# A change to a kernel

A Trainium2 kernel in raw Bass. Each change is traced through the code before it is run; then its result is given, and at the end why.

## The inputs

From the reference program:

~~~python
kernel_name = 'mk_flamingo_gated_d2_seqx_r8_ba0e2f'
~~~

The reference program's inputs, by name, type and shape:

~~~text
x: float32 [8, 56, 128]
ctx_1024: float32 [8, 1500, 128]
g_xattn: float32 [2]
g_ffn: float32 [2]
L0_ffn_w_q: float32 [128, 1024]
L0_ffn_keys: float32 [8, 32, 2, 64]
L0_ffn_w_down: float32 [8192, 128]
L0_ffn_w_up: float32 [8192, 128]
L1_xattn_Wq: float32 [128, 128]
L1_xattn_bq: float32 [128]
L1_xattn_Wk: float32 [128, 128]
L1_xattn_bk: float32 [128]
L1_xattn_Wv: float32 [128, 128]
L1_xattn_bv: float32 [128]
L1_xattn_Wo: float32 [128, 128]
L1_xattn_bo: float32 [128]
L1_ffn_W_router: float32 [128, 8]
L1_ffn_b_router: float32 [8]
L1_ffn_W1: float32 [8, 128, 512]
L1_ffn_b1: float32 [8, 512]
L1_ffn_W2: float32 [8, 512, 128]
L1_ffn_b2: float32 [8, 128]
~~~

## The kernel

This version passes the check below. Parts that the changes do not touch are left out, as marked.

~~~python
from contextlib import ExitStack
import concourse.bass as bass
from concourse import mybir
ALU = mybir.AluOpType
ACT = mybir.ActivationFunctionType
AX_X = mybir.AxisListType.X
F32 = mybir.dt.float32
BF16 = mybir.dt.bfloat16
F16 = mybir.dt.float16
I32 = mybir.dt.int32
U32 = mybir.dt.uint32
P = 128
# ... lines 13 to 16 left out
def build_gated_layers(nc, x_T, ctx_T, ctx_nat, g_xattn, g_ffn, weights, fold_w, w_tab, W1, W2, out):
    NB, NJ, D = out.shape
    NI = ctx_T.shape[1] // NB
    TOK = NB * NJ
    LB = P // NB
    C = 100
    NS = NI // C
    assert NS * C == NI and NS < LB and D == P
    BS = LB * (NJ + NS - 2)
    assert NI <= 2048
    STEPS = NJ + NS - 1
    PADJ = NS - 1
    JW = NJ + PADJ
    SLOT = C + 1
# ... lines 31 to 33 left out
    PIECE = 500
    NPIECE = NI // PIECE
# ... lines 36 to 40 left out
    TB = 5
# ... lines 42 to 44 left out
    STORES = 8
    DT_STEPS = PIECE // C
    NHK, NK = 8, 32
    FOLD = fold_w.shape[1] // 3 * 2
    NH = 16
    DH = D // NH
    HQ = NH * NJ
    NCH = -(-NI // P)
    VT, VTW = NH // 2, 2 * DH + 1
    VW = VT * VTW
    UNITS = NH // 2 * NPIECE
    PRODUCTS = ((0, 0), (1, 0), (2, 0), (0, 2), (0, 1), (1, 1))
    NPR = len(PRODUCTS) * 2 * DH
    KPIECE = 375
    KPB = NI // KPIECE
    NKP = NB * KPB
# ... lines 61 to 67 left out
    assert all(DUE[b * NCH + MAXROW_AT - 1] >= (b + 1) * UNITS for b in range(NB - 1))
    NE, F = W1.shape[0], W1.shape[2]
    FC = F // P
    TT = TOK // 4
# ... lines 72 to 78 stand in the diff
    FIRST_HOP_GROUP, LOOSE = 3, 4
    item = lambda n: n + (n >= 2)
    NITEMS = VG + 1
# ... lines 82 to 86 left out
    with ExitStack() as ctx:
        def sb(name, shape, dt=F32):
            return ctx.enter_context(nc.sbuf_tensor(name, shape, dt))
        def sem(name):
            return ctx.enter_context(nc.semaphore(name))
        banks = ctx.enter_context(nc.psum_tensor("banks", [P, 8, 512], F32))
        ps = [banks[:, i, :] for i in range(8)]
        ctxT = sb("ctxT", [P, NB * NI])
        N_DIST, N_NAT, N_JUMP, N_R = NB * BS + P, 4 * NS * D, NJ * C, (STEPS + 1) * SLOT
        arena = sb("arena", [P, N_DIST + N_NAT + N_JUMP + N_R])
# ... lines 97 to 100 left out
        N_B = TB * C
        NVALS = NCH * NB * VW + 32
# ... lines 103 to 112 left out
        o_fold = NVALS + 6 * HQ
# ... lines 114 to 118 left out
        R = arena[:, o_R:]
# ... lines 120 to 129 left out
        def later(rows, n, dt=F32):
# ... lines 131 to 145 left out
        ident = sb("ident", [P, P])
# ... lines 147 to 152 left out
        Wk_sb, cols = weight(D), weight(3)
        Wq_sb, Wv_sb = weight(D), weight(D)
        WoAB = weight(2 * D).rearrange("p (a d) -> p a d", a=2)
# ... lines 156 to 161 stand in the diff
        blk = sb("blk", [P, P])
        first = sb("first", [P, NB])
# ... lines 164 to 170 left out
        rowc2 = sb("rowc2", [C, NS])
        rowc21 = sb("rowc21", [C, NS])
# ... lines 173 to 175 left out
        ZW = STEPS + 1
        zt = mring[:, 0:NB * ZW].rearrange("p (b j) -> p b j", b=NB)
        hit_at = mring[:, NB * ZW:NB * ZW + 2 * SLOT]
# ... lines 179 to 186 stand in the diff
        Am = work[0:C, o_am:o_am + A_RING * 2 * NJ].rearrange("c (a n) -> c a n", a=A_RING)
        g4 = sb("g4", [P, 4])
        gt = sb("gt", [P, 4])
        x_tok = sb("x_tok", [TT, 4, D])
        xT = sb("xT", [P, TOK])
# ... lines 192 to 194 left out
        xnT = sb("xnT", [P, TOK])
# ... lines 196 to 211 left out
        gath = arena[0:TT, o_kp:o_kp + 4 * NHK * 2 * D].rearrange("p (t h d) -> p t h d", t=4, h=NHK)
# ... lines 213 to 215 left out
        KPW = NH // 2 * NI // 2
        kp_words = [ctxT[:, 0:KPW], ctxT[:, KPW:2 * KPW], arena[:, o_kp:o_kp + KPW]]
        KP = [w.bitcast(BF16).rearrange("p (m i) -> p m i", m=NH // 2) for w in kp_words]
        assert o_kp + 4 * NHK * 2 * D <= o_R + N_R and KPW <= 4 * NHK * 2 * D
        QP = arena[:, o_att + 2 * HQ:o_att + 6 * HQ].bitcast(BF16).rearrange(
            "p (m b n) -> p m b n", m=NH // 2, b=NB)
# ... lines 222 to 224 left out
        QS = later(P, 3 * 2 * TOK, BF16).rearrange("p (x n) -> p x n", x=3)
# ... lines 226 to 230 left out
        both = arena[:, o_att + 6 * HQ:o_att + 6 * HQ + 8 * NJ]
        assert o_att + 6 * HQ + 8 * NJ <= N_DIST + N_NAT + N_JUMP + N_R
        o_pick = o_att + 6 * HQ + 8 * NJ
        picks = arena[:, o_pick:o_pick + NH // 2 * 3 * NPR // 2].bitcast(BF16).rearrange(
            "p (m x n) -> p m x n", m=NH // 2, x=3)
# ... lines 236 to 238 left out
        OAB = QS.rearrange("p x n -> p (x n)").bitcast(F32)[:, 0:2 * TOK].rearrange("p (a n) -> p a n", a=2)
# ... lines 240 to 295 left out
        s_ex = sem("rows_summed")
        s_u = sem("sums_copied")
        s_uT = sem("sums_transposed")
# ... lines 299 to 301 left out
        s_tabs = sem("attention_tables_step")
# ... lines 303 to 306 left out
        s_kd = [sem(f"key_parts_stored{r}") for r in range(STORES)]
        s_kpl = [[sem(f"key_parts_loaded{r}_{half}") for half in range(2)] for r in range(3)]
        s_am = sem("path_starts_ready")
        s_pm = sem("path_masks_ready")
        s_qs = sem("queries_split")
# ... lines 312 to 318 stand in the diff
        s_xnk = sem("tokens_transposed")
        s_xnc = sem("tokens_copied")
        s_sim = sem("similarities_ready")
        s_picked = sem("similarities_used")
        s_idx = sem("experts_chosen")
# ... lines 324 to 327 left out
        s_up = sem("expert_rows_scaled")
        s_oT = sem("memory_output_transposed")
# ... lines 330 to 332 left out
        s_vp = sem("values_projected")
        s_vc = sem("values_copied")
        s_kp = sem("keys_projected")
        s_q = sem("queries_projected")
        s_q4 = sem("queries_of_heads_ready")
# ... lines 338 to 367 left out
        def piece(a, u):
            n, g = u // PAIRS, u % PAIRS
            return a.rearrange("p (b i) -> p b i", b=NB)[:, 2 * g:2 * g + 2, n * PIECE:(n + 1) * PIECE]
        def rises_of(k):
            o = N_B - C if k == NCODES - 1 else 0
            return rises[:, o:o + CODES[k][1] * C]
# ... lines 374 to 381 stand in the diff
            sp.dma_start(xT[:, :], x_T[:, :]).then_inc(s_x, 16)
# ... lines 383 to 388 stand in the diff
                sp.dma_start(key_parts[n // KPB, :, :, i:i + KPIECE].rearrange("x p i -> p x i"),
                             kq[n % STORES]).then_inc(s_kd[n % STORES], 16)
            for n in range(NKP):
                store_keys(n)
                if n == 4:
                    sp.wait_ge(s_turn, UN)
# ... lines 395 to 405 left out
            def load_key_parts(b):
                for c, (kx, _) in enumerate(PRODUCTS):
                    if b < 2 and c >= 2:
                        sp.wait_ge(s_kpl[b][c % 2], 16 * (c // 2))
                    sp.dma_start(KP[b % 3][c:NPR:len(PRODUCTS), :, :],
                                 key_parts[b, kx].rearrange("(m r) i -> r m i", r=2 * DH)
                                 ).then_inc(s_kpl[b % 3][c % 2], 16)
# ... lines 413 to 423 stand in the diff
            sp.wait_ge(s_s2, NCH * (NB - NB % 3))
            sp.dma_start(W1s, W1.rearrange("e d f -> d e f")).then_inc(s_w12, 16)
            sp.dma_start(W2s, W2.rearrange("e (c p) d -> p (e c) d", p=P)).then_inc(s_w12, 16)
            sp.wait_ge(s_fc, 1)
            sp.dma_start(out.rearrange("b j d -> (b j) d").rearrange("(t p) d -> p t d", t=4),
                         x_tok[:, :, :]).then_inc(s_out, 16)
            sp.wait_ge(s_out, 16)
        @block.gpsimd
        def _(pool):
            n = 0
            def done(ins):
# ... lines 435 to 440 stand in the diff
            done(nc.gpsimd.memset(blk[:, :], 1.0))
            done(nc.gpsimd.iota(twice[:, :], [[1, 2 * SLOT]], base=-int(OFF), channel_multiplier=0,
                                allow_small_or_imprecise_dtypes=True))
            done(nc.gpsimd.iota(rowc2[:, :], [[2 * SLOT, NS]], base=2 - int(OFF), channel_multiplier=2,
# ... lines 445 to 457 left out
            s_t = s_tabs
            done2 = lambda ins: ins.then_inc(s_t, 1)
# ... lines 460 to 471 left out
            for r in range(STORES):
                pool.wait_ge(s_kd[r], 16 * len(range(r, NKP, STORES)))
# ... lines 474 to 476 left out
            pool.wait_ge(s_eb, 1)
# ... lines 478 to 488 stand in the diff
            done2(nc.gpsimd.affine_select(out=identb, in_=identb, compare_op=ALU.not_equal, fill=1.0, base=0,
                                          pattern=[[-1, P]], channel_multiplier=1))
            pool.wait_ge(s_vp, item(2))
            nc.gpsimd.memset(picks, 0.0).then_inc(s_picks, 1)
            pool.wait_ge(s_picks, 1)
            own = ident[:, :].rearrange("p (m r) -> p m r", r=G)
            for c, (_, qx) in enumerate(PRODUCTS):
                nc.gpsimd.tensor_copy(picks[:, :, qx, c::len(PRODUCTS)], own).then_inc(s_picks, 1)
            for t in range(4):
                pool.wait_ge(s_idx, t + 1)
                for h in range(NHK):
                    c = t * NHK + h
# ... lines 501 to 518 stand in the diff
            for part in range(3):
# ... lines 520 to 526 stand in the diff
                steps += 1
# ... lines 528 to 547 left out
        def _(act):
# ... lines 549 to 594 left out
            def values_copied(n):
                b, i = n // (NCH // 4), n % (NCH // 4)
                if 4 * n == split:
                    act.wait_ge(s_vz, 5)
                act.wait_ge(s_vp, item(n) + 1)
                tail = NI - (NCH - 1) * P if i == NCH // 4 - 1 else P
                for r, c0, c1 in ((P, 0, 4),) if tail == P else ((P, 0, 3), (tail, 3, 4)):
                    dst = vals[0:r, (b * NCH + 4 * i + c0) * VW:(b * NCH + 4 * i + c1) * VW].rearrange(
                        "p (c g w) -> p c g w", g=VT, w=VTW)
                    last = nc.scalar.activation(
                        dst[:, :, :, 0:2 * DH],
                        ps[item(n) % 2][0:r, c0 * D:c1 * D].rearrange("p (c g w) -> p c g w", g=VT, w=2 * DH),
                        ACT.Copy)
                last.then_inc(s_vc, 1)
# ... lines 609 to 636 left out
            for n in range(NKP, NKP + 2):
                key_step(n)
            act.wait_ge(s_small, 32)
            nc.scalar.activation(gt[:, :], g4[:, :], ACT.Tanh).then_inc(s_gate, 1)
# ... lines 641 to 653 stand in the diff
                for par in range(2):
                    nc.scalar.activation(U[64 * par:64 * par + NJ, g, :], ps[SUM_BANK[g]][64 * par:64 * par + NJ, 0:D],
                                         ACT.Copy).then_inc(s_u, 1)
            def deviation(k):
                lo, hi = LN_COLS[k]
                act.wait_ge(s_var, k + 2)
                nc.scalar.activation(rstd[:, lo:hi], ps[LN_BANK[k]][:, lo:hi], ACT.Sqrt, bias=epsc[:, 0:1]
# ... lines 661 to 667 stand in the diff
            def up(t):
                act.wait_ge(s_coef, t + 1)
                for h in range(NHK):
                    nc.scalar.activation(gath[:, t, h, D:], gath[:, t, h, D:], ACT.Copy, scale=hcol[:, t, h:h + 1]
                                         ).then_inc(s_up, 1)
            def queries(t):
                lo, hi = TILE_COLS[t]
                act.wait_ge(s_q, t + 1)
# ... lines 676 to 682 stand in the diff
                for p in range(NH // 4):
# ... lines 684 to 713 stand in the diff
            def head_sums(b):
# ... lines 715 to 724 left out
            for b in range(NB):
                for c in range(NCH):
# ... lines 727 to 729 left out
                    rows = min(P, NI - c * P)
# ... lines 731 to 733 left out
                    nc.scalar.activation(
                        Pt[0:rows, g % 2, :].rearrange("p (a n) -> p a n", a=2),
                        banks[0:rows, 2 + 2 * (g % 2):4 + 2 * (g % 2), 0:HQ // 2], ACT.Exp,
                        scale=float(DH) ** -0.5).then_inc(s_exp, 1)
# ... lines 738 to 772 left out
        def _(ve):
# ... lines 774 to 810 left out
            def centre(k):
                lo, hi = LN_COLS[k]
                ve.wait_ge(s_mean, k + 2)
                link(nc.vector.tensor_tensor(xc[:, lo:hi], xT[:, lo:hi], ps[LN_BANK[k]][:, lo:hi], ALU.subtract))
                nc.vector.tensor_tensor(xsq[:, lo:hi], xc[:, lo:hi], xc[:, lo:hi], ALU.mult).then_inc(s_cen, 1)
            def scale(k):
                lo, hi = LN_COLS[k]
                ve.wait_ge(s_std, k + 2)
                link(nc.vector.reciprocal(rstd[:, lo:hi], rstd[:, lo:hi]))
                nc.vector.tensor_tensor(xnT[:, lo:hi], xc[:, lo:hi], rstd[:, lo:hi], ALU.mult).then_inc(s_xn, 1)
# ... lines 821 to 842 left out
            def d2_of(u):
# ... lines 844 to 847 left out
                nc.vector.tensor_scalar(sd[:, u % D_RING, :], ps[4 + u % 2][:, 0:PIECE], bbc[:, g:g + 1], 0.0,
                                        ALU.add, ALU.max).then_inc(s_d2, 1)
# ... lines 850 to 872 stand in the diff
                    ve.wait_ge(s_sim, t + 1)
                    sims = ps[7][0:TT, :].rearrange("p (g k) -> p g k", k=NK)
                    eq = prod[0:TT, 0:2 * NHK * NK]
# ... lines 876 to 889 left out
                def down(t):
                    ve.wait_ge(s_xnc, t + 1)
                    ve.wait_ge(s_gath[t], 16 * NHK)
                    link(nc.vector.tensor_tensor(pr, gath[:, t, :, 0:D], x_tok[:, t, :].unsqueeze(1).broadcast_to(
                        [TT, NHK, D]), ALU.mult))
                def dots(t):
                    nc.vector.tensor_reduce(hcol[:, t, :], pr, AX_X, ALU.add).then_inc(s_hcol, 1)
                    ve.wait_ge(s_hcol, t + 1)
                def coefficients(t):
                    ve.wait_ge(s_gelu, t + 1)
                    nc.vector.tensor_tensor(hcol[:, t, :], hcol[:, t, :], score[:, t, :], ALU.mult).then_inc(s_coef, 1)
# ... lines 901 to 907 stand in the diff
                    ve.wait_ge(s_q4, t + 1)
                    lo, hi = 4 * NJ * t, 4 * NJ * (t + 1)
                    q, parts = Qm[:, lo:hi], QS[:, :, lo:hi]
                    link(nc.vector.tensor_copy(parts[:, 0, :], q))
# ... lines 912 to 972 stand in the diff
                nc.vector.tensor_reduce(mx3[:, b % 2, u // NPIECE, u % NPIECE:u % NPIECE + 1],
                                        ps[score_bank(k)][0:2 * NJ, 0:PIECE], AX_X, ALU.max).then_inc(s_mx, 1)
            def attention_layer():
                def split_maxima(b, step):
                    if step == 0:
                        ve.wait_ge(s_mx, UNITS * (b + 1))
# ... lines 979 to 1052 left out
            def expert_layer():
# ... lines 1054 to 1083 left out
                for e in range(NE):
# ... lines 1085 to 1087 left out
                    ins = nc.vector.scalar_tensor_tensor(
# ... lines 1089 to 1178 left out
        def _(pe):
            def mean_of(k):
                lo, hi = LN_COLS[k]
                nc.tensor.matmul(ps[LN_BANK[k]][:, lo:hi], meanw[:, :], xT[:, lo:hi], start=True, stop=True
                                 ).then_inc(s_mean, 1)
            def variance_of(k):
                lo, hi = LN_COLS[k]
                pe.wait_ge(s_cen, k + 3)
                nc.tensor.matmul(ps[LN_BANK[k]][:, lo:hi], meanw[:, :], xsq[:, lo:hi], start=True, stop=True
                                 ).then_inc(s_var, 1)
            def dots(u):
                n, g = u // PAIRS, u % PAIRS
                pe.wait_ge(s_ctx[u], 16)
                if u < 2:
                    pe.wait_ge(s_xm, u + 1)
                else:
                    pe.wait_ge(s_d2, u - 1)
                for h in range(2):
                    nc.tensor.matmul(ps[4 + u % 2][h * J64:(h + 1) * J64, 0:PIECE], xm2[:, 2 * g + h, :],
                                     piece(ctxT, u)[:, h, :], start=True, stop=False, skip_group_check=True)
                pe.wait_ge(s_sq, u + 1)
                for h in range(2):
                    last = nc.tensor.matmul(ps[4 + u % 2][h * J64:(h + 1) * J64, 0:PIECE], ones[:, 0:J64],
                                            sqT[:, u % SQ_RING, h, :], start=False, stop=True,
                                            skip_group_check=True)
                last.then_inc(s_dot, 1)
# ... lines 1205 to 1320 left out
            for half in range(2):
                last = nc.tensor.matmul(ps[4 + half][0:C, 0:NB // 2 * ZW], ones[:, 0:C],
                                        zt[:, half * NB // 2:(half + 1) * NB // 2, :].rearrange("p b j -> p (b j)"),
                                        start=True, stop=True)
            last.then_inc(s_eb, 1)
            def sums(g, slabs):
                for s in slabs:
                    if s == 0:
                        pe.wait_ge(s_nat2[2 * g], 16)
# ... lines 1330 to 1349 stand in the diff
                if t == 0:
                    pe.wait_ge(s_vc, 3)
                else:
                    pe.wait_ge(s_idx, t)
# ... lines 1354 to 1403 stand in the diff
                for half in range(2):
                    last = nc.tensor.matmul(ps[1][:, lo:hi], WoAB[:, half, :], OAB[:, half, lo:hi],
                                            start=(half == 0), stop=(half == 1))
                last.then_inc(s_wo, 1)
            def row_scores(b, u):
                k = b * UNITS + u
                if u == 0:
                    for half in range(2):
# ... lines 1412 to 1424 stand in the diff
                if b >= 2:
                    pe.wait_ge(s_ob, b - 1)
                for pair in range(NH // 2):
                    last = nc.tensor.transpose(maxrows[b % 2][:, pair, :], npart[:, pair, :],
                                               identb[0:2 * NJ, 0:2 * NJ])
                last.then_inc(s_nmt, 1)
            def weigh_values(g):
                b, c = g // NCH, g % NCH
                rows = min(P, NI - c * P)
# ... lines 1434 to 1436 left out
                for t in range(VT):
                    q, o = 32 * (t % 4), (t // 4) * 2 * NJ
                    v0 = (g * VT + t) * VTW
                    last = nc.tensor.matmul(ps[6 + b % 2][q:q + 32, o:o + 2 * NJ], vals[0:rows, v0:v0 + 32],
                                            Pt[0:rows, g % 2, 2 * t * NJ:2 * (t + 1) * NJ],
# ... lines 1442 to 1477 stand in the diff
                    if g >= 2:
                        pe.wait_ge(s_exp, g - 1)
                    units = [(1 + k // UNITS, k % UNITS) for k in range(DUE[g - 1] if g else 0, DUE[g])]
                    for m in range(NH // 2):
                        if m % 4 == 0 and len(units) > 1:
                            row_scores(*units.pop(0))
# ... lines 1484 to 1491 stand in the diff
                    if g >= 1:
# ... lines 1493 to 1562 left out
def laid_weights(inputs, np):
# ... lines 1564 to 1569 left out
    NE = v("ffn_b2").shape[0]
# ... lines 1571 to 1604 left out
~~~

## The check

Each version is built for the chip and then run in the instruction-level simulator with its race detector on. The run must end, and the outputs must be finite and agree with the reference within bounds. A version can fail by a data race, a semaphore race, a deadlock, NaN or inf, wrong values, a read of memory that it has not written, or a refusal by the build. The simulator fills memory that was never written with NaN and refuses most reads of bytes that still belong to an earlier tile.

## Change 1, to the kernel above

~~~diff
--- before.py
+++ after.py
@@ -72,7 +72,8 @@
     CUT = 3 * TT
     TILE_COLS = tuple((t * TT, (t + 1) * TT) for t in range(4))
     LN_COLS = ((0, TOK),) + 2 * TILE_COLS + ((0, CUT), (CUT, TOK))
-    LN_BANK = (0,) + 4 * (6,) + 4 * (0,) + (0, 3)
+    LN_BANK = (0, 6, 3, 2, 6) + 2 * (0, 5) + (0, 3)
+    QR_BANK = (1, 2, 6, 7)
     ATT = 9
     VG = NCH // 4 * NB
     VALUES_IN = {NTB - 2: range(2), NTB - 1: range(2, 3)}
@@ -156,6 +157,10 @@
         bvAB, Wr, b1s, b2s, brB = weight(2), weight(W1.shape[0]), weight(NE * F // P), weight(NE), weight(NE)[0:TT, :]
         assert at == weights.shape[1]
         key_parts = nc.dram_tensor("key_parts", (NB, 3, P, NI), BF16, kind="Internal").ap()
+        ones_row = nc.dram_tensor("ones_row", (NH // 2, NI), BF16, kind="Internal").ap()
+        ONE_P = 16
+        ones_src = arena[0:ONE_P, N_DIST:N_DIST + NH // 2 * NI // 2 // ONE_P]
+        assert NH // 2 * NI // 2 // ONE_P <= N_B
         G = 2 * DH
         meanw = sb("meanw", [P, P])
         ones = sb("ones", [P, P])
@@ -179,8 +184,13 @@
         EB = work[0:C, 6 * N_B:6 * N_B + NB * ZW].rearrange("c (b j) -> c b j", b=NB)
         assert NB * ZW + 2 * SLOT <= 2 * N_B and NB * ZW <= 2 * N_B
         o_pm = o_kp + 3 * NW - o_R
-        assert o_pm + 2 * NS * 2 * NJ <= N_R
-        Pm = R[0:C, o_pm:o_pm + 2 * NS * 2 * NJ].rearrange("c (r s n) -> c r s n", r=2, s=NS)
+        Pm = R[0:C, o_pm:o_pm + NS * 2 * NJ].rearrange("c (s n) -> c s n", s=NS)
+        A3_RING = 5
+        o_a3 = o_pm + NS * 2 * NJ
+        assert o_a3 + A3_RING * 6 * NJ <= N_R
+        Am3 = R[0:C, o_a3:o_a3 + A3_RING * 6 * NJ].rearrange("c (r n) -> c r n", r=A3_RING)
+        Pm3 = arena[0:C, NVALS:NVALS + NS * 6 * NJ].rearrange("c (s n) -> c s n", s=NS)
+        assert NVALS + NS * 6 * NJ <= o_fold
         U = work[:, 8 * N_B:8 * N_B + NB // 2 * D].rearrange("p (t d) -> p t d", d=D)
         o_am = 8 * N_B + NB // 2 * D
         A_RING = 8
@@ -312,7 +322,9 @@
         s_ql = sem("query_parts_laid")
         s_qpa = sem("query_parts_copied_by_act")
         s_picks = sem("row_picks_ready")
-        s_one = sem("ones_rows_ready")
+        s_ones = sem("ones_filled")
+        s_oned = sem("ones_stored")
+        s_one = [sem(f"ones_rows_loaded{r}") for r in range(3)]
         s_wqT = sem("memory_query_weights_loaded")
         s_vz = sem("value_tiles_filled")
         s_xr = sem("hidden_state_updated")
@@ -374,8 +386,8 @@
         def left_of(k):
             return left_last[:, :] if k == NCODES - 1 else left[k % 2][:, 0:CODES[k][1] * C]
         R_slot = lambda k, n, lo, cnt: view(R[:, :], [[SLOT, n], [1, cnt]], k * SLOT + lo)
-        score_bank = lambda k: 3 + k % 3 if k < UNITS else k % 2
-        score_ring = lambda k: 3 if k < UNITS else 2
+        score_bank = lambda k: 3 + k % 2 if k < UNITS else k % 2
+        score_ring = lambda k: 2
         block = ctx.enter_context(nc.Block())
         @block.sync
         def _(sp):
@@ -383,6 +395,9 @@
             for u in range(UN):
                 sp.dma_start(piece(ctxT, u), piece(ctx_T, u)).then_inc(s_ctx[u], 16)
             sp.dma_start(wts[:, :], weights[:, :]).then_inc(s_w, 16)
+            sp.wait_ge(s_ones, 1)
+            sp.dma_start(ones_row.rearrange("m i -> (m i)").rearrange("(p w) -> p w", p=ONE_P), ones_src.bitcast(BF16)
+                         ).then_inc(s_oned, 16)
             def store_keys(n):
                 sp.wait_ge(s_kx[2], n + 1)
                 i = n % KPB * KPIECE
@@ -413,11 +428,18 @@
             for r in range(STORES):
                 sp.wait_ge(s_kd[r], 16 * len(range(r, NKP, STORES)))
             sp.wait_ge(s_ex, NB // 2)
+            def load_ones(r):
+                sp.dma_start(KP[r][NPR:NPR + 3, :, :], ones_row.unsqueeze(0).broadcast_to([3, NH // 2, NI])
+                             ).then_inc(s_one[r], 16)
+            sp.wait_ge(s_oned, 16)
             load_key_parts(0)
+            load_ones(0)
             sp.wait_ge(s_vp, NITEMS)
             load_key_parts(1)
+            load_ones(1)
             sp.wait_ge(s_oT, 4)
             load_key_parts(2)
+            load_ones(2)
             for b in range(3, NB):
                 sp.wait_ge(s_s2, NCH * (b - 2))
                 load_key_parts(b)
@@ -435,6 +457,8 @@
                 nonlocal n
                 n += 1
                 ins.then_inc(s_pool, 1)
+            nc.gpsimd.memset(ones_src, 1.0 + 0x3F80 / 2.0 ** 23).then_inc(s_ones, 1)
+            pool.wait_ge(s_ones, 1)
             done(nc.gpsimd.memset(ident[:, :], 0.0))
             done(nc.gpsimd.iota(pidx[:, :], [[1, 1]], base=0, channel_multiplier=1))
             done(nc.gpsimd.memset(first[:, :], 0.0))
@@ -478,11 +502,9 @@
             done2(nc.gpsimd.iota(kiota, [[0, 2 * NHK], [1, NK]], base=-NK, channel_multiplier=0,
                                  allow_small_or_imprecise_dtypes=True))
             pool.wait_ge(s_t, 5)
-            done2(nc.gpsimd.memset(QP[NPR:P, :, :, :], 0.0))
-            pool.wait_ge(s_t, 6)
             done2(nc.gpsimd.memset(sel, 0.0))
             done2(nc.gpsimd.memset(identb, 0.0))
-            pool.wait_ge(s_t, 8)
+            pool.wait_ge(s_t, 7)
             selv = sel.rearrange("p (t m) -> p t m", m=32)
             done2(nc.gpsimd.affine_select(out=selv, in_=selv, compare_op=ALU.not_equal, fill=1.0, base=-2 * DH,
                                           pattern=[[-32, 4], [0, 32]], channel_multiplier=1))
@@ -501,18 +523,9 @@
                     nc.gpsimd.indirect_dma_start(
                         out=gath[:, t, h, :], out_offset=None, in_=w_tab[:, :],
                         in_offset=bass.IndirectOffsetOnAxis(ap=idx[:, c:c + 1], axis=0)).then_inc(s_gath[t], 16)
-            pool.wait_ge(s_t, 10)
-            pool.wait_ge(s_ex, NB // 2)
+            pool.wait_ge(s_t, 9)
+            pool.wait_ge(s_oT, 4)
             pool.wait_ge(s_picks, 1 + len(PRODUCTS))
-            for r in range(3):
-                if r == 2:
-                    pool.wait_ge(s_oT, 4)
-                if r:
-                    pool.wait_ge(s_one, r)
-                if r == 1:
-                    pool.wait_ge(s_vp, NITEMS)
-                nc.gpsimd.memset(kp_words[r][NPR:P, :], 1.0 + 0x3F80 / 2.0 ** 23).then_inc(s_one, 1)
-            pool.wait_ge(s_one, 3)
             nc.gpsimd.iota(eiota[:, :, :], [[0, 4], [1, NE]], base=-NE, channel_multiplier=0,
                            allow_small_or_imprecise_dtypes=True).then_inc(s_et, 1)
             nc.gpsimd.memset(sele, 0.0).then_inc(s_et, 1)
@@ -520,7 +533,7 @@
                 pool.wait_ge(s_et, 2 + part)
                 nc.gpsimd.affine_select(out=sele, in_=sele, compare_op=ALU.not_equal, fill=1.0, base=-part * NE,
                                         pattern=[[-1, NE], [0, P]], channel_multiplier=1).then_inc(s_et, 1)
-            pool.wait_ge(s_t, 10)
+            pool.wait_ge(s_t, 9)
             steps = 0
             def step(ins):
                 nonlocal steps
@@ -641,13 +654,19 @@
             nc.scalar.activation(warm[:, :], epsc[:, :], ACT.Sqrt)
             for n in range(FIRST_HOP_GROUP, VG - LOOSE):
                 values_copied(n)
-            def path_starts(g, slabs):
+            def path_starts(slabs):
                 for s in slabs:
-                    i = g * NS + s
-                    if i >= A_RING:
-                        act.wait_ge(s_pm, i - A_RING + 1)
-                    nc.scalar.activation(Am[:, i % A_RING, :].rearrange("c (b j) -> c b j", j=NJ),
-                                         EB[:, 2 * g:2 * g + 2, s:s + NJ], ACT.Relu, scale=-1.0,
+                    if s >= A_RING:
+                        act.wait_ge(s_pm, s - A_RING + 1)
+                    nc.scalar.activation(Am[:, s % A_RING, :].rearrange("c (b j) -> c b j", j=NJ),
+                                         EB[:, 0:2, s:s + NJ], ACT.Relu, scale=-1.0,
+                                         bias=rowc21[:, s:s + 1]).then_inc(s_am, 1)
+            def other_starts(slabs):
+                for s in slabs:
+                    if s >= A3_RING:
+                        act.wait_ge(s_pm, NS + s - A3_RING + 1)
+                    nc.scalar.activation(Am3[:, s % A3_RING, :].rearrange("c (b j) -> c b j", j=NJ),
+                                         EB[:, 2:NB, s:s + NJ], ACT.Relu, scale=-1.0,
                                          bias=rowc21[:, s:s + 1]).then_inc(s_am, 1)
             def path_sums(g):
                 act.wait_ge(s_ex, g + 1)
@@ -661,7 +680,7 @@
                                      ).then_inc(s_std, 1)
             def tokens_copied(t):
                 act.wait_ge(s_xnk, t + 1)
-                nc.scalar.activation(x_tok[:, t, :], ps[6][0:TT, 0:D], ACT.Copy).then_inc(s_xnc, 1)
+                nc.scalar.activation(x_tok[:, t, :], ps[LN_BANK[1 + t]][0:TT, 0:D], ACT.Copy).then_inc(s_xnc, 1)
             def gelu(t):
                 act.wait_ge(s_hcol, t + 1)
                 nc.scalar.activation(hcol[:, t, :], hcol[:, t, :], ACT.Gelu).then_inc(s_gelu, 1)
@@ -676,7 +695,7 @@
                 q4 = Qm.rearrange("p (b a q) -> p b a q", b=NB, a=2)
                 for a in range(2):
                     last = nc.scalar.activation(q4[:, 2 * t:2 * t + 2, a, :],
-                                                ps[0][:, lo:hi].rearrange("p (b q) -> p b q", q=NJ), ACT.Identity,
+                                                ps[LN_BANK[5 + t]][:, lo:hi].rearrange("p (b q) -> p b q", q=NJ), ACT.Identity,
                                                 bias=bqh[:, a:a + 1], scale=hm[:, a:a + 1])
                 last.then_inc(s_q4, 1)
             def query_rows(t):
@@ -684,30 +703,48 @@
                     act.wait_ge(s_ql, t * NH // 4 + p + 1)
                     nc.scalar.activation(
                         QP[0:NPR, 2 * p:2 * p + 2, 2 * t:2 * t + 2, :],
-                        ps[1 + p % 2][0:NPR, 0:8 * NJ].rearrange("p (m b n) -> p m b n", m=2, b=2), ACT.Copy
+                        ps[QR_BANK[p]][0:NPR, 0:8 * NJ].rearrange("p (m b n) -> p m b n", m=2, b=2), ACT.Copy
                         ).then_inc(s_qpa, 1)
             act.wait_ge(s_ebc, 2)
-            path_starts(0, range(NS))
-            for t in range(4):
-                if t < 3:
-                    path_starts(t + 1, range(A_RING))
-                path_sums(t)
-                deviation(1 + t)
-                if t < 3:
-                    path_starts(t + 1, range(A_RING, NS))
-                else:
-                    gelu(0)
-                    up(0)
-                tokens_copied(t)
-                values_copied(VG - LOOSE + t)
-            for t in range(4):
-                if t < 3:
-                    gelu(t + 1)
-                deviation(5 + t)
-                if t < 3:
-                    up(t + 1)
-                queries(t)
-                query_rows(t)
+            path_starts(range(NS))
+            other_starts(range(A3_RING))
+            path_sums(0)
+            deviation(1)
+            other_starts(range(A3_RING, NS))
+            tokens_copied(0)
+            path_sums(1)
+            path_sums(2)
+            deviation(2)
+            tokens_copied(1)
+            path_sums(3)
+            deviation(3)
+            tokens_copied(2)
+            values_copied(VG - LOOSE)
+            deviation(4)
+            gelu(0)
+            values_copied(VG - LOOSE + 1)
+            tokens_copied(3)
+            up(0)
+            values_copied(VG - LOOSE + 2)
+            values_copied(VG - LOOSE + 3)
+            deviation(5)
+            gelu(1)
+            up(1)
+            queries(0)
+            query_rows(0)
+            gelu(2)
+            deviation(6)
+            up(2)
+            queries(1)
+            query_rows(1)
+            deviation(7)
+            queries(2)
+            query_rows(2)
+            gelu(3)
+            up(3)
+            deviation(8)
+            queries(3)
+            query_rows(3)
             def maxima_rows(b):
                 act.wait_ge(s_nmt, b + 1)
                 nc.scalar.activation(QP[NPR:NPR + 3, :, b, :], maxrows[b % 2], ACT.Copy).then_inc(s_nmc, 1)
@@ -850,23 +887,28 @@
             for u in range(PAIRS + 2):
                 d2_of(u)
             def memory_layer():
-                def masks(g, slabs):
+                def masks(slabs):
                     for s in slabs:
-                        i = g * NS + s
-                        if s == 0 and g >= 2:
-                            ve.wait_ge(s_ex, g - 1)
-                        ve.wait_ge(s_am, i + 1)
+                        ve.wait_ge(s_am, s + 1)
                         nc.vector.scalar_tensor_tensor(
-                            out=Pm[:, g % 2, s, :].rearrange("c (b j) -> c b j", j=NJ),
-                            in0=EB[:, 2 * g:2 * g + 2, s + 1:s + 1 + NJ], scalar=rowc2[:, s:s + 1],
-                            in1=Am[:, i % A_RING, :].rearrange("c (b j) -> c b j", j=NJ), op0=ALU.is_ge, op1=ALU.min
+                            out=Pm[:, s, :].rearrange("c (b j) -> c b j", j=NJ),
+                            in0=EB[:, 0:2, s + 1:s + 1 + NJ], scalar=rowc2[:, s:s + 1],
+                            in1=Am[:, s % A_RING, :].rearrange("c (b j) -> c b j", j=NJ), op0=ALU.is_ge, op1=ALU.min
+                            ).then_inc(s_pm, 1)
+                def other_masks(slabs):
+                    for s in slabs:
+                        ve.wait_ge(s_am, NS + s + 1)
+                        nc.vector.scalar_tensor_tensor(
+                            out=Pm3[:, s, :].rearrange("c (b j) -> c b j", j=NJ),
+                            in0=EB[:, 2:NB, s + 1:s + 1 + NJ], scalar=rowc2[:, s:s + 1],
+                            in1=Am3[:, s % A3_RING, :].rearrange("c (b j) -> c b j", j=NJ), op0=ALU.is_ge, op1=ALU.min
                             ).then_inc(s_pm, 1)
                 def add_alignment(t):
                     ve.wait_ge(s_uT, t + 1)
                     lo, hi = TILE_COLS[t]
                     x3 = xT[:, lo:hi].rearrange("p (a j) -> p a j", j=NJ)
                     nc.vector.scalar_tensor_tensor(
-                        out=x3, in0=ps[6][:, t * P:(t + 1) * P].rearrange("p (a j) -> p a j", a=2)[:, :, 0:NJ],
+                        out=x3, in0=ps[LN_BANK[1 + t]][:, 0:P].rearrange("p (a j) -> p a j", a=2)[:, :, 0:NJ],
                         scalar=gt[:, 0:1], in1=x3, op0=ALU.mult, op1=ALU.add).then_inc(s_xr, 1)
                     ve.wait_ge(s_xr, t + 1)
                 def choose(t):
@@ -901,7 +943,7 @@
                 def add_memory(t):
                     lo, hi = TILE_COLS[t]
                     ve.wait_ge(s_oT, t + 1)
-                    nc.vector.scalar_tensor_tensor(out=xT[:, lo:hi], in0=ps[0][:, lo:hi], scalar=gt[:, 2:3],
+                    nc.vector.scalar_tensor_tensor(out=xT[:, lo:hi], in0=ps[LN_BANK[5 + t]][:, lo:hi], scalar=gt[:, 2:3],
                                                    in1=xT[:, lo:hi], op0=ALU.mult, op1=ALU.add).then_inc(s_xr, 1)
                     ve.wait_ge(s_xr, 5 + t)
                 def split_queries(t):
@@ -912,61 +954,74 @@
                     link(nc.vector.tensor_tensor(q, q, parts[:, 0, :], ALU.subtract))
                     link(nc.vector.tensor_copy(parts[:, 1, :], q))
                     nc.vector.tensor_tensor(parts[:, 2, :], q, parts[:, 1, :], ALU.subtract).then_inc(s_qs, 1)
-                masks(0, range(NS))
-                for t in range(4):
-                    add_alignment(t)
-                    if t < 3:
-                        masks(t + 1, range(4))
-                    else:
-                        down(0)
-                    centre(1 + t)
-                    if t < 3:
-                        masks(t + 1, range(4, A_RING))
-                    else:
-                        dots(0)
-                    scale(1 + t)
-                    if t < 3:
-                        masks(t + 1, range(A_RING, NS))
-                    else:
-                        coefficients(0)
-                    if t == 0:
-                        ve.wait_ge(s_tabs, 5)
-                    choose(t)
-                for t in range(2):
-                    down(t + 1)
-                    add_memory(t)
-                    dots(t + 1)
-                    centre(5 + t)
-                    coefficients(t + 1)
-                    scale(5 + t)
-                    split_queries(t)
-                for u in range(3):
-                    reduce_scores(0, u)
+                beside = iter(range(UNITS))
+                def some_maxima(count):
+                    for _ in range(count):
+                        reduce_scores(0, next(beside))
+                masks(range(NS))
+                for r in range(STORES):
+                    ve.wait_ge(s_kd[r], 16 * len(range(r, NKP, STORES)))
+                add_alignment(0)
+                other_masks(range(3))
+                centre(1)
+                other_masks(range(3, A3_RING))
+                scale(1)
+                other_masks(range(A3_RING, NS))
+                ve.wait_ge(s_tabs, 5)
+                choose(0)
+                add_alignment(1)
+                centre(2)
+                add_alignment(2)
+                scale(2)
+                centre(3)
+                choose(1)
+                scale(3)
+                add_alignment(3)
+                down(0)
+                centre(4)
+                dots(0)
+                choose(2)
+                scale(4)
+                coefficients(0)
+                choose(3)
+                add_memory(0)
+                down(1)
+                centre(5)
+                dots(1)
+                scale(5)
+                coefficients(1)
+                split_queries(0)
+                add_memory(1)
+                down(2)
+                centre(6)
+                dots(2)
+                some_maxima(1)
+                scale(6)
+                coefficients(2)
+                some_maxima(2)
+                split_queries(1)
+                some_maxima(2)
+                add_memory(2)
+                some_maxima(1)
+                centre(7)
+                some_maxima(2)
+                scale(7)
+                some_maxima(2)
+                split_queries(2)
                 down(3)
-                add_memory(2)
-                reduce_scores(0, 3)
+                some_maxima(1)
                 dots(3)
-                centre(7)
-                reduce_scores(0, 4)
+                some_maxima(1)
                 coefficients(3)
-                reduce_scores(0, 5)
-                scale(7)
-                reduce_scores(0, 6)
-                reduce_scores(0, 7)
-                split_queries(2)
-                reduce_scores(0, 8)
-                reduce_scores(0, 9)
+                some_maxima(4)
                 add_memory(3)
-                reduce_scores(0, 10)
+                some_maxima(1)
                 centre(8)
-                for u in (11, 12):
-                    reduce_scores(0, u)
+                some_maxima(2)
                 scale(8)
-                for u in (13, 14, 15):
-                    reduce_scores(0, u)
+                some_maxima(2)
                 split_queries(3)
-                for u in range(16, UNITS):
-                    reduce_scores(0, u)
+                some_maxima(3)
             def reduce_scores(b, u):
                 k = b * UNITS + u
                 ve.wait_ge(s_s1, k + 1)
@@ -1330,20 +1385,21 @@
                         pe.wait_ge(s_nat2[2 * g + 1], 16)
                         if g >= 2:
                             pe.wait_ge(s_u, 2 * (g - 1))
-                    pe.wait_ge(s_pm, NS * g + s + 1)
+                    pe.wait_ge(s_pm, NS * min(g, 1) + s + 1)
                     for par in range(2):
                         b = 2 * g + par
                         last = nc.tensor.matmul(ps[SUM_BANK[g]][64 * par:64 * par + NJ, 0:D],
-                                                Pm[:, g % 2, s, par * NJ:(par + 1) * NJ],
+                                                (Pm3[:, s, (b - 2) * NJ:(b - 1) * NJ] if g else
+                                                 Pm[:, s, par * NJ:(par + 1) * NJ]),
                                                 nat[b][:, s * D:(s + 1) * D],
                                                 start=(s == 0), stop=(s == NS - 1), skip_group_check=True)
                 if slabs[-1] == NS - 1:
                     last.then_inc(s_ex, 1)
             def sums_transposed(t):
                 pe.wait_ge(s_u, 2 * (t + 1))
-                if t >= 1:
-                    pe.wait_ge(s_xnc, t)
-                nc.tensor.transpose(ps[6][:, t * P:(t + 1) * P], U[:, t, :], ident[:, :]).then_inc(s_uT, 1)
+                if t == 3:
+                    pe.wait_ge(s_xnc, 1)
+                nc.tensor.transpose(ps[LN_BANK[1 + t]][:, 0:P], U[:, t, :], ident[:, :]).then_inc(s_uT, 1)
             def similarities(t):
                 lo, hi = TILE_COLS[t]
                 pe.wait_ge(s_xn, 1 + t)
@@ -1354,50 +1410,78 @@
                 nc.tensor.matmul(ps[7][0:TT, :], xnT[:, lo:hi], fold[:, :], start=True, stop=True).then_inc(s_sim, 1)
             def tokens(t):
                 lo, hi = TILE_COLS[t]
-                nc.tensor.transpose(ps[6][0:TT, 0:D], xnT[:, lo:hi], ident[:, :]).then_inc(s_xnk, 1)
-            sums(0, range(NS))
-            for t in range(4):
-                sums_transposed(t)
+                nc.tensor.transpose(ps[LN_BANK[1 + t]][0:TT, 0:D], xnT[:, lo:hi], ident[:, :]).then_inc(s_xnk, 1)
+            def mean_of_tile(t):
                 pe.wait_ge(s_xr, t + 1)
                 mean_of(1 + t)
-                if t < 3:
-                    sums(t + 1, range(4))
-                variance_of(1 + t)
-                if t < 3:
-                    sums(t + 1, range(4, A_RING))
-                similarities(t)
-                tokens(t)
-                if t < 3:
-                    sums(t + 1, range(A_RING, NS))
+            def loose_values(t):
                 for i in range(4 * (VG - LOOSE + t), 4 * (VG - LOOSE + t + 1)):
                     value(i)
+            sums(0, range(NS))
+            sums_transposed(0)
+            mean_of_tile(0)
+            sums(1, range(3))
+            variance_of(1)
+            sums(1, range(3, A3_RING))
+            similarities(0)
+            tokens(0)
+            sums(1, range(A3_RING, NS))
+            sums(2, range(8))
+            sums_transposed(1)
+            mean_of_tile(1)
+            sums(2, range(8, NS))
+            variance_of(2)
+            sums_transposed(2)
+            sums(3, range(8))
+            mean_of_tile(2)
+            similarities(1)
+            tokens(1)
+            sums(3, range(8, NS))
+            variance_of(3)
+            sums_transposed(3)
+            similarities(2)
+            mean_of_tile(3)
+            tokens(2)
+            loose_values(0)
+            variance_of(4)
+            loose_values(1)
+            similarities(3)
+            tokens(3)
+            loose_values(2)
+            loose_values(3)
             def heads_summed(t):
                 lo, hi = TILE_COLS[t]
                 if t == 0:
                     pe.wait_ge(s_vc, NITEMS)
+                elif t >= 2:
+                    pe.wait_ge(s_q4, t - 1)
                 for h in range(NHK):
                     pe.wait_ge(s_up, t * NHK + h + 1)
-                    last = nc.tensor.matmul(ps[0][:, lo:hi], gath[:, t, h, D:], ident[0:TT, 0:TT],
+                    last = nc.tensor.matmul(ps[LN_BANK[5 + t]][:, lo:hi], gath[:, t, h, D:], ident[0:TT, 0:TT],
                                             start=(h == 0), stop=(h == NHK - 1))
                 last.then_inc(s_oT, 1)
             def queries(t):
                 lo, hi = TILE_COLS[t]
                 pe.wait_ge(s_xn, 5 + t)
-                nc.tensor.matmul(ps[0][:, lo:hi], Wq_sb, xnT[:, lo:hi], start=True, stop=True).then_inc(s_q, 1)
+                nc.tensor.matmul(ps[LN_BANK[5 + t]][:, lo:hi], Wq_sb, xnT[:, lo:hi], start=True, stop=True).then_inc(s_q, 1)
             def query_rows(t):
                 pe.wait_ge(s_qs, t + 1)
                 if t == 0:
                     pe.wait_ge(s_picks, 1 + len(PRODUCTS))
+                    pe.wait_ge(s_xnc, 4)
+                    pe.wait_ge(s_idx, 4)
+                else:
+                    pe.wait_ge(s_qpa, t * NH // 4)
                 cols0 = 4 * NJ * t
-                for p in range(NH // 4):
-                    if t or p >= 2:
-                        pe.wait_ge(s_qpa, t * NH // 4 + p - 1)
-                    for m in (2 * p, 2 * p + 1):
-                        for x in range(3):
-                            last = nc.tensor.matmul(ps[1 + p % 2][0:NPR, m % 2 * 4 * NJ:(m % 2 + 1) * 4 * NJ],
-                                                    picks[:, m, x, :], QS[:, x, cols0:cols0 + 4 * NJ],
+                for m2 in range(2):
+                    for x in range(3):
+                        for p in range(NH // 4):
+                            last = nc.tensor.matmul(ps[QR_BANK[p]][0:NPR, m2 * 4 * NJ:(m2 + 1) * 4 * NJ],
+                                                    picks[2 * G * p:2 * G * (p + 1), 2 * p + m2, x, :],
+                                                    QS[2 * G * p:2 * G * (p + 1), x, cols0:cols0 + 4 * NJ],
                                                     start=(x == 0), stop=(x == 2))
-                    last.then_inc(s_ql, 1)
+                            if m2 == 1 and x == 2:
+                                last.then_inc(s_ql, 1)
             def project_output(part):
                 lo, hi = LN_COLS[ATT + part]
                 pe.wait_ge(s_ob, hi // NJ)
@@ -1412,13 +1496,10 @@
                         pe.wait_ge(s_kpl[b % 3][half], 16 * len(PRODUCTS) // 2 * (b // 3 + 1))
                     if b == 0:
                         pe.wait_ge(s_qpa, NH // 4)
-                    elif b < 3:
-                        pe.wait_ge(s_one, b + 1)
                 if k % UNITS >= score_ring(k) or k > UNITS:
                     pe.wait_ge(s_mx, k - score_ring(k) + 1)
-                rows = NPR if b == 0 else P
-                nc.tensor.matmul(ps[score_bank(k)][0:2 * NJ, 0:PIECE], QP[0:rows, u // NPIECE, b, :],
-                                 KP[b % 3][0:rows, u // NPIECE, (u % NPIECE) * PIECE:(u % NPIECE + 1) * PIECE],
+                nc.tensor.matmul(ps[score_bank(k)][0:2 * NJ, 0:PIECE], QP[0:NPR, u // NPIECE, b, :],
+                                 KP[b % 3][0:NPR, u // NPIECE, (u % NPIECE) * PIECE:(u % NPIECE + 1) * PIECE],
                                  start=True, stop=True).then_inc(s_s1, 1)
             def maxima_to_rows(b):
                 pe.wait_ge(s_np, b + 1)
@@ -1442,36 +1523,53 @@
                                             start=(c == 0 and t < 4), stop=(c == NCH - 1),
                                             skip_group_check=True)
                 last.then_inc(s_pv, 1)
-            for t in range(2):
-                heads_summed(t)
-                pe.wait_ge(s_xr, 5 + t)
-                mean_of(5 + t)
-                variance_of(5 + t)
-                queries(t)
-                query_rows(t)
             beside = iter(range(UNITS))
             def some_scores(count):
                 for _ in range(count):
                     row_scores(0, next(beside))
-            some_scores(3)
-            for t in range(2, 4):
-                heads_summed(t)
-                some_scores(1)
+            def mean_of_memory(t):
                 pe.wait_ge(s_xr, 5 + t)
                 mean_of(5 + t)
-                some_scores(1 if t == 2 else 2)
-                variance_of(5 + t)
-                some_scores(2)
-                queries(t)
-                some_scores(2)
-                query_rows(t)
-                some_scores(1 if t == 2 else UNITS - 17)
+            heads_summed(0)
+            mean_of_memory(0)
+            variance_of(5)
+            queries(0)
+            heads_summed(1)
+            query_rows(0)
+            mean_of_memory(1)
+            some_scores(2)
+            variance_of(6)
+            some_scores(1)
+            queries(1)
+            some_scores(2)
+            heads_summed(2)
+            query_rows(1)
+            some_scores(1)
+            mean_of_memory(2)
+            some_scores(2)
+            variance_of(7)
+            some_scores(1)
+            queries(2)
+            some_scores(1)
+            query_rows(2)
+            some_scores(6)
+            heads_summed(3)
+            some_scores(1)
+            mean_of_memory(3)
+            some_scores(2)
+            variance_of(8)
+            some_scores(1)
+            queries(3)
+            some_scores(2)
+            query_rows(3)
+            some_scores(2)
             pe.wait_ge(s_qpa, NH)
-            pe.wait_ge(s_tabs, 10)
-            pe.wait_ge(s_one, 1)
+            pe.wait_ge(s_tabs, 9)
             maxima_to_rows(0)
             for b in range(NB):
                 pe.wait_ge(s_nmc, b + 1)
+                if b < 3:
+                    pe.wait_ge(s_one[b], 16)
                 for c in range(NCH):
                     g = b * NCH + c
                     rows = min(P, NI - c * P)
@@ -1484,8 +1582,8 @@
                         bank = ps[2 + 2 * (g % 2) + m // (NH // 4)]
                         o = m % (NH // 4) * 2 * NJ
                         last = nc.tensor.matmul(bank[0:rows, o:o + 2 * NJ],
-                                                KP[b % 3][:, m, c * P:c * P + rows],
-                                                QP[:, m, b, :], start=True, stop=True)
+                                                KP[b % 3][0:NPR + 3, m, c * P:c * P + rows],
+                                                QP[0:NPR + 3, m, b, :], start=True, stop=True)
                     last.then_inc(s_s2, 1)
                     for unit in units:
                         row_scores(*unit)
~~~

### Trace

1. The diff, hunk by hunk.
   - `LN_BANK` spreads the four alignment tiles over banks 6, 3, 2, 6 and the memory tiles over 0, 5, 0, 5; `QR_BANK` is new.
   - New DRAM `ones_row`, and `ones_src` in the arena at `N_DIST`.
   - `Pm` is halved; new `Am3` ring in R and `Pm3` at arena word `NVALS`.
   - `s_one` becomes three semaphores; `s_ones` and `s_oned` are new.
   - Score banks go from 3 to 2.
   - SP stores the ones row early and loads it into rows 96:99 of each KP.
   - Pool loses the QP memset and the KP memsets; `s_tabs` counts shift from 10 to 9.
   - ACT, VE and PE get flat schedules. Masks for batches 2..7 are made together.
   - `query_rows` uses 32-row tiles; score matmuls use rows 0:96 or 0:99.

2. Sizes. `KPIECE` 375 and `PIECE` 500 with `NI <= 2048` give NI=1500, so NS=15, NCH=12, NPIECE=3. `Am3` holds `6 * NJ` for `EB[:, 2:NB]`, so NB=8. UNITS=24, NPR=96, G=16, VW=8*17=136, NVALS=12*8*136+32=13088. TT=2*NJ is a partition count, so NJ is at most 64.

3. Counts. `some_scores`: 2+1+2+1+2+1+1+6+1+2+1+2+2=24. `some_maxima`: 1+2+2+1+2+2+1+1+4+1+2+2+3=24. Both equal UNITS. `s_tabs`: 5, then sel and identb make 7, then two selects make 9; PE and Pool wait for 9. These agree.

4. Deadlock in the alignment part?
   - PE `sums(0)` needs `s_pm` 15. `sums_transposed(0)` needs `s_u` 2, given by `path_sums(0)`, which ACT reaches after five starts that wait for nothing.
   - `other_starts(5..)` waits `s_pm >= 16`, met by VE's first other mask before `centre(1)`.
   - `sums(2)` needs `s_u >= 2`. `sums_transposed(1)` needs 4, and ACT gives it before it waits `s_ex >= 3`. PE then finishes `sums(2, range(8, NS))` after VE's `add_alignment(1)`; `centre(2)` releases `variance_of(2)`.
   - `add_alignment(2)` needs `s_uT` 3, after `path_sums(2)`.
   - `similarities(3)` needs `s_idx >= 3`, and VE's `choose(2)` stands before `scale(4)`.
   - No cycle.

5. Deadlock in the memory part?
   - `heads_summed(1)` stands before `query_rows(0)`; it needs `up(1)`, which ACT issues before `queries(0)`, and `coefficients(1)`, which VE issues before `split_queries(0)`.
   - Score k=2 waits `s_mx >= 1`; VE's first `some_maxima(1)` precedes `scale(6)`.
   - Middle trip, k=10..15: VE has taken ten maxima by then and takes u=10 before `dots(3)`, u=11 after it and 12..15 before `add_memory(3)`. `coefficients(3)` needs `gelu(3)`, which ACT reaches after `query_rows(2)`.
   - Last, k=23 waits `s_mx >= 22`, and VE takes 21..23 after `split_queries(3)`.
   - No cycle.

6. PSUM banks. `query_rows` row tiles p=0..3 run to banks 1, 2, 6, 7, one bank each, which meets the rule in the Trainium skill's PSUM page that different row tiles may not share a bank at once. The first trip waits `s_xnc` 4 (banks 2, 6), `s_idx` 4 (bank 7) and, earlier, `s_vc` NITEMS (bank 1). Later trips wait `s_qpa >= 4t`. Each accumulation group starts at x=0 and ends at x=2, and the other group in the bank has finished. Slicing `picks` to 32 rows drops only zeros, since `own` puts 16 rows per m. Banks 0 and 5 are re-used behind `s_q4 >= t - 1`. `SUM_BANK` is left out; whether it avoids 2 and 3 cannot be read.

7. KP rows. The matmul reads `KP[b % 3][0:NPR + 3]` after `s_one[b]` 16. Key loads write only partitions 0:96, so the ones persist. QP rows 96:99 come from `maxima_rows` behind `s_nmc`. Rows 99:128 are read nowhere, so the lost memsets leave no hole.

8. `Pm`, `Am3`: 30·NJ + 30·NJ words equals the old 60·NJ. The gather for t=3 needs `s_idx` 4, after all sums. `Pm3` takes 90·NJ words at NVALS and ends before `o_fold` at +96·NJ; VE waits every `s_kd` first. QP at the same place would be written only after `s_ql`, which follows every sum on PE. Closed so far as printed.

9. `ones_src`: who re-uses these bytes, and after what? Pool writes `arena[0:16, N_DIST:N_DIST + 375]` (8*1500/2/16=375 words). SP waits `s_ones`, then `sp.dma_start(ones_row...).then_inc(s_oned, 16)` reads them. The bit pattern 0x3F803F80 is two bf16 ones, so the value is right.
   The only wait on `s_oned` is `sp.wait_ge(s_oned, 16)`, after `sp.wait_ge(s_ex, NB // 2)`. So `s_oned` itself reaches another engine only through what SP does later, for example through `s_kpl` or `s_one`.

10. Is the region rewritten before that? With NJ at most 64, N_DIST = 8*16*(NJ+13)+128 is at most 9984. `NVALS` is 13088, and `o_fold = NVALS + 6*HQ` and `Pm3` at `NVALS` lay the arena out with the values in words 0:NVALS; the line that defines `vals` is left out. On that layout words N_DIST..N_DIST+374 lie inside `vals`. For NJ=64 the offset 9984 is chunk 73 of 136 words, group n=18, on partitions that include 0:16. `values_copied(n)` runs over `range(FIRST_HOP_GROUP, VG - LOOSE)`, that is 3..19, before `path_starts`. Its printed waits are `s_vz` and `s_vp`. It stands ahead of every sum, while SP reaches its `s_oned` wait only after every sum.

11. Could another semaphore order the DMA read before this write? `s_kd` is raised by later DMAs of the same queue. The Trainium skill's DMA page says completion is not FIFO per issuing engine, and the ordering an author has is the completion semaphore. `s_oned` is new in this diff, so no left-out line can wait on it. The assert `<= N_B` bounds the neighbour but orders nothing. The suspicion stands: a write after read by DMA without order. The DMA is short and issued very early, so the bytes will in practice be right; only a detector that judges by ordering reports it.

12. Weighing. Counts, deadlock and numerics close. The one open finding is the missing wait on `s_oned` between the store of `ones_src` and the next writer of that arena region. It rests on the layout of step 10, whose defining lines are left out, so doubt remains. The forecast is a data race on the arena words at `N_DIST`; if that region were untouched until the attention layer, the version would pass.

Verdict before the run: it fails with a data race (chance of passing: 45 in 100).

### Result

The version passed the check. It also gave the right result on a Trainium2 chip.

## Why change 1 passed

A near version failed with a data race:

~~~text
PsumBankConflict: PSUM bank conflict (core 0): Activation READ(banks) and the earlier PE WRITE(banks) both use PSUM bank 0, partitions 0-31, and nothing orders them: the earlier instruction is PE instruction #654 and engine Activation is only synchronized with PE instructions through #653.
Prior Instruction I-4257 :  PE Matmult wait:S[expert_rows_scaled]>=9 out=[dt.float32@banks_set+112:[[4096, 128], [1, 112]]] in=[dt.float32@ident_set:[[128, 112], [1, 112]], dt.float32@arena_set+22240:[[29411, 112], [1, 128]]] start_tensor_calc=True stop_tensor_calc=False tile_size=(128, 128) tile_position=(0, 0) 
[cut]
~~~

From that version to this one:

~~~diff
--- before.py
+++ after.py
@@ -73,5 +73,5 @@
     TILE_COLS = tuple((t * TT, (t + 1) * TT) for t in range(4))
     LN_COLS = ((0, TOK),) + 2 * TILE_COLS + ((0, CUT), (CUT, TOK))
-    LN_BANK = (0, 6, 3, 2, 6) + 4 * (0,) + (0, 3)
+    LN_BANK = (0, 6, 3, 2, 6) + 2 * (0, 5) + (0, 3)
     QR_BANK = (1, 2, 6, 7)
     ATT = 9
@@ -387,6 +387,6 @@
             return left_last[:, :] if k == NCODES - 1 else left[k % 2][:, 0:CODES[k][1] * C]
         R_slot = lambda k, n, lo, cnt: view(R[:, :], [[SLOT, n], [1, cnt]], k * SLOT + lo)
-        score_bank = lambda k: 3 + k % 3 if k < UNITS else k % 2
-        score_ring = lambda k: 3 if k < UNITS else 2
+        score_bank = lambda k: 3 + k % 2 if k < UNITS else k % 2
+        score_ring = lambda k: 2
         block = ctx.enter_context(nc.Block())
         @block.sync
@@ -696,5 +696,5 @@
                 for a in range(2):
                     last = nc.scalar.activation(q4[:, 2 * t:2 * t + 2, a, :],
-                                                ps[0][:, lo:hi].rearrange("p (b q) -> p b q", q=NJ), ACT.Identity,
+                                                ps[LN_BANK[5 + t]][:, lo:hi].rearrange("p (b q) -> p b q", q=NJ), ACT.Identity,
                                                 bias=bqh[:, a:a + 1], scale=hm[:, a:a + 1])
                 last.then_inc(s_q4, 1)
@@ -944,5 +944,5 @@
                     lo, hi = TILE_COLS[t]
                     ve.wait_ge(s_oT, t + 1)
-                    nc.vector.scalar_tensor_tensor(out=xT[:, lo:hi], in0=ps[0][:, lo:hi], scalar=gt[:, 2:3],
+                    nc.vector.scalar_tensor_tensor(out=xT[:, lo:hi], in0=ps[LN_BANK[5 + t]][:, lo:hi], scalar=gt[:, 2:3],
                                                    in1=xT[:, lo:hi], op0=ALU.mult, op1=ALU.add).then_inc(s_xr, 1)
                     ve.wait_ge(s_xr, 5 + t)
@@ -1454,7 +1454,9 @@
                 if t == 0:
                     pe.wait_ge(s_vc, NITEMS)
+                elif t >= 2:
+                    pe.wait_ge(s_q4, t - 1)
                 for h in range(NHK):
                     pe.wait_ge(s_up, t * NHK + h + 1)
-                    last = nc.tensor.matmul(ps[0][:, lo:hi], gath[:, t, h, D:], ident[0:TT, 0:TT],
+                    last = nc.tensor.matmul(ps[LN_BANK[5 + t]][:, lo:hi], gath[:, t, h, D:], ident[0:TT, 0:TT],
                                             start=(h == 0), stop=(h == NHK - 1))
                 last.then_inc(s_oT, 1)
@@ -1462,5 +1464,5 @@
                 lo, hi = TILE_COLS[t]
                 pe.wait_ge(s_xn, 5 + t)
-                nc.tensor.matmul(ps[0][:, lo:hi], Wq_sb, xnT[:, lo:hi], start=True, stop=True).then_inc(s_q, 1)
+                nc.tensor.matmul(ps[LN_BANK[5 + t]][:, lo:hi], Wq_sb, xnT[:, lo:hi], start=True, stop=True).then_inc(s_q, 1)
             def query_rows(t):
                 pe.wait_ge(s_qs, t + 1)
~~~

The riskiest place is PE issuing `heads_summed(1)` before `query_rows(0)`, while ACT may still be reading tile 0's queries from PSUM.

The near version has `4 * (0,)` for the memory tiles. Its message names the clash: the PE matmul waiting for `expert_rows_scaled` 9 (t=1, h=0: 8+0+1) writes bank 0 at column 112, and an Activation read of bank 0 is ordered only through PE #653. That read is the `Identity` in ACT's `queries(0)`: PE issues its `queries(0)` matmul directly before `heads_summed(1)`, so #653 is that matmul, and `act.wait_ge(s_q, t + 1)` covers it but not the next one. Disjoint columns do not help. The Trainium skill's PSUM page says two engines collide per bank and quadrant, and the message applies that rule.

Here `2 * (0, 5)` puts tile 1 in bank 5, and the ACT, VE and PE users follow through `LN_BANK[5 + t]`. Tiles 2 and 3 return to banks 0 and 5 behind `pe.wait_ge(s_q4, t - 1)`, raised after ACT's last read of tiles 0 and 1. `score_bank` uses `3 + k % 2`, leaving bank 5 free of batch-0 scores. The near version on a chip: not run.

The trace in hindsight. Steps 10 to 12 went wrong in what they concluded. They turned an unshown layout of `vals` into a forecast of a race on `ones_src`. The pass and the correct chip result do not bear it out.

Step 10 listed the `s_vz` wait and never followed it. It also worked at NJ=64. The message's column 112 makes TT 112 and NJ 56, so `N_DIST` is 8960. On the assumed layout the overlap is groups 16 and 17, not 18. The value of `split` is not printed, so the wait under `if 4 * n == split` may stand ahead of them. Which order protects `ones_src`, or whether `vals` lies there, the evidence does not pin. Step 11's rule that completion is not FIFO per issuing engine is sound, and a pass does not overturn it.

Step 6 met the real risk in one sentence, "Banks 0 and 5 are re-used behind `s_q4 >= t - 1`". It did not take t=1, which has no such wait and rests on bank 5 alone, nor check `score_bank` against bank 5.

To carry over. When a change moves a PE write ahead of work that used to separate it from another engine's read, list the PSUM bank of each and find the wait or the separate bank that keeps them apart. Disjoint columns of one bank are no protection.
